# A change to a kernel

A Trainium2 kernel in raw Bass. Each change is traced through the code before it is run; then its result is given, and at the end why.

## The inputs

From the reference program:

~~~python
kernel_name = 'mk_xattn_ffn_d2_seqx_r8_28faa9'
~~~

The reference program's inputs, by name, type and shape:

~~~text
x: float32 [4, 512, 128]
ctx_1024: float32 [4, 77, 128]
mask_BxSxS2_ik0: int32 [4, 512, 77]
L0_xattn_fm_w: float32 [8, 8]
L0_xattn_fm_b: float32 [8]
L0_xattn_fc_w: float32 [128, 256]
L0_xattn_fc_b: float32 [128]
L0_ffn_gate_W: float32 [128, 8]
L0_ffn_W1: float32 [8, 128, 64]
L0_ffn_b1: float32 [8, 64]
L0_ffn_W2: float32 [8, 64, 128]
L0_ffn_b2: float32 [8, 128]
L0_ffn_Ws1: float32 [128, 64]
L0_ffn_bs1: float32 [64]
L0_ffn_Ws2: float32 [64, 128]
L0_ffn_bs2: float32 [128]
L0_ffn_route_scale: float32 []
L1_xattn_Wq: float32 [128, 128]
L1_xattn_bq: float32 [128]
L1_xattn_Wk: float32 [128, 128]
L1_xattn_bk: float32 [128]
L1_xattn_Wv: float32 [128, 128]
L1_xattn_bv: float32 [128]
L1_xattn_Wo: float32 [128, 128]
L1_xattn_bo: float32 [128]
L1_ffn_gate_w: float32 [8, 128]
L1_ffn_gate_up_w: float32 [8, 1024, 128]
L1_ffn_down_w: float32 [8, 128, 512]
~~~

## The kernel

This version passes the check below. Parts that the changes do not touch are left out, as marked.

~~~python
from contextlib import ExitStack
import concourse.bass as bass
from concourse import mybir
F32 = mybir.dt.float32
F32R = mybir.dt.float32r
BF16 = mybir.dt.bfloat16
I32 = mybir.dt.int32
ALU = mybir.AluOpType
ACT = mybir.ActivationFunctionType
AX = mybir.AxisListType
P = 128
NB, SEQ, D = 4, 512, 128
NI = SEQ // P
KEYS = 77
HEADS, HD, FD = 16, 8, 16
GH = 4
NG = HEADS // GH
GK = GH * KEYS
R = P // GH
E0, H0 = 8, 64
E1, F1 = 8, 512
NT = NB * NI
CH = 2
ROWS = NT * P
NBLK = CH * NT + E1 - 1
EPS = 1e-5
BIG = 3.0e38
SCALE = float(D) ** -0.5
UNUSED = -1.0e4
RING = 4
STEPS = NB * NG
def maxima(G, part):
    if part == 2:
        return [(NB - 1, n) for n in range(NI)] if G == 2 * NG - 1 else []
    if G < 2 * NG:
        b, n = G // NG + 1, NI * (G % NG) + 2 * part
    elif G < 3 * NG - 1:
        b, n = NB - 1, NI * (G % NG + 1) + 2 * part
    else:
        return []
    return [(b, n), (b, n + 1)]
TURN_MAX = {NG - 1: 1, 2 * NG - 1: 2, 3 * NG - 2: 3}
TURN_KEYS = {2: 1, NG: 2, 2 * NG + 1: 3}
TURN_XN = {1: 2, NG + 1: 3}
EARLY = 2
GR = 32
FC_ROW = 3 * E0 + 1
BR = 3 * GR
HOT_DVE = 27
VAL_DVE = 8
XR = 4
UNROLL = 8
PACK = 6
LOOP0 = 4
LOOP1 = LOOP0 + (NBLK - 1 - LOOP0) // UNROLL * UNROLL
def two_layer_kernel(nc, A, out):
    with ExitStack() as ctx:
        def sem(name):
            return ctx.enter_context(nc.semaphore(name))
        def sb(name, shape, dt=F32, at=ctx):
            return at.enter_context(nc.sbuf_tensor(name, shape, dt))
        ps = ctx.enter_context(nc.psum_tensor("ps", [P, 8, 512], F32))
        bank = [ps[:, i, :] for i in range(8)]
# ... lines 64 to 69 left out
        ident = sb("ident", [P, P])
# ... lines 71 to 77 left out
        W2 = pack1[:, E0 * H0 + H0 + E0:E0 * H0 + H0 + E0 + 4 * D].rearrange("p (c d) -> p c d", c=4)
        b1 = pack1[:, E0 * H0 + H0 + E0 + 4 * D:E0 * H0 + H0 + E0 + 4 * D + 4]
        Ws2 = sb("Ws2", [P, D])
# ... lines 81 to 83 left out
        b2s = sb("b2s", [BR, D], BF16)
# ... lines 85 to 110 left out
        l0 = ExitStack()
        qs = sb("qs", [P, NB, NG, SEQ], at=l0)
        qh = sb("qh", [P, 2, NG, SEQ], F32R, at=l0)
        kst = sb("kst", [P, NG, NB * KEYS + P - KEYS], at=l0)
        kb = sb("kb", [P, NB, NG, GK], F32R, at=l0)
        Vx = sb("Vx", [P, NB, NG * P], at=l0)
        ex = sb("ex", [P, RING, 2, SEQ], at=l0)
        oT = sb("oT", [P, 2, SEQ], at=l0)
        ctxT = sb("ctxT", [P, NB * KEYS], at=l0)
        pack0 = sb("pack0", [P, P + 2 + GH], at=l0)
# ... lines 121 to 126 left out
        KT = sb("KT", [P, NB * KEYS], at=l0)
        VT = sb("VT", [P, NB * KEYS], at=l0)
        mx = sb("mx", [P, 2, NI, HEADS], at=l0)
        mT = sb("mT", [HEADS, 2, SEQ], at=l0)
        rec = sb("rec", [P, 2, NI, GH], at=l0)
        on = sb("on", [P, 2, NI, HEADS * FD], at=l0)
        onT = sb("onT", [P, NI, 2, P], at=l0)
        l0.close()
        mlp = ExitStack()
        hraw = sb("hraw", [P, 2, SEQ], at=mlp)
        hg = sb("hg", [P, 2, 4, SEQ], at=mlp)
        hs = sb("hs", [P, 2, SEQ // 2], at=mlp)
        gT3 = sb("gT3", [BR, NB, SEQ], BF16, at=mlp)
        mlp.close()
        r_hot = sb("r_hot", [P, CH * NT, P], BF16)
        b_val = sb("b_val", [P, CH * NT, 2, NBLK], BF16)
        slots = ExitStack()
        b_hot = sb("b_hot", [P, CH * NT, NBLK], BF16, at=slots)
        slots.close()
        gl = sb("gl", [P, 2, F1])
        hh = sb("hh", [P, 2, F1])
        hhT = sb("hhT", [P, 2, 4, P])
        xg = sb("xg", [P, XR, D])
        xghi = sb("xghi", [P, 2, P], F32R)
        xglo = sb("xglo", [P, 2, P], F32R)
        yb = sb("yb", [P, 2, D])
        sc = sb("sc", [P, 2, NI, KEYS])
        scm = sb("scm", [P, 2, NI])
        pr = sb("pr", [P, NB, NI, KEYS])
        prT = sb("prT", [KEYS, 2, SEQ])
        srec = sb("srec", [P, 2, NI])
        uphi = sb("uphi", [P, E1 * 2 * F1], F32R)
        dnT = sb("dnT", [P, E1 * F1])
        onehot = sb("onehot", [P, CH, NT, E1])
        wgt = sb("wgt", [P, CH, NT])
        cnt = sb("cnt", [P, NT + 1, E1], BF16)
        lower = sb("lower", [P, P], BF16)
        onesb = sb("onesb", [P, P], BF16)
        before = sb("before", [P, E1, E1])
        iota_n = sb("iota_n", [P, E1, NT])
        iota_k = sb("iota_k", [P, NBLK])
        iota_r = sb("iota_r", [P, P], BF16)
        tile_q = sb("tile_q", [P, CH * NT], BF16)
        p_one = sb("p_one", [P, 1])
        pad_row = sb("pad_row", [P, NBLK])
        m_n = sb("m_n", [P, E1])
        m_cmp = sb("m_cmp", [P, E1, NT])
        m_nb = sb("m_nb", [P, E1])
        m_bb = sb("m_bb", [P, E1])
        m_ce = sb("m_ce", [P, E1])
        m_lt = sb("m_lt", [P, E1, E1])
        m_at = sb("m_at", [P, NT, E1])
        m_pos = sb("m_pos", [P, CH * NT])
        m_posi = sb("m_posi", [P, 3, CH * NT], I32)
# ... lines 181 to 192 left out
        xn_dram = nc.dram_tensor("xn_dram", (ROWS, D), F32, kind="Internal").ap()
        y_dram = nc.dram_tensor("y_dram", (CH * ROWS + NBLK * P, D), F32, kind="Internal").ap()
        XT3 = (5, 0, 5, 0)
        def load_sem(name):
            return sem("ld_" + name)
        ld_x = [load_sem(f"x{b}") for b in range(NB)]
        ld_l0, ld_ctx, ld_w, ld_small, ld_mask = (load_sem(n) for n in ("l0", "ctx", "w", "small", "mask"))
        ld_up = [load_sem(f"up{e}") for e in range(E1)]
        ld_dn = [load_sem(f"dn{e}") for e in range(E1)]
        stored = sem("stored")
        pool_ident, pool_const, pool_moe, pool_mask, pool_pad, pool_kb = (
            sem("pool_" + n) for n in ("ident", "const", "moe", "mask", "pad", "kb"))
        pool_rstd, pool_bias = sem("pool_rstd"), sem("pool_bias")
        dve_zero, pool_zero, pool_qh = sem("dve_zero"), sem("pool_zero"), sem("pool_qh")
        dve_link = sem("dve_link")
        dve_bz, pe_kz, act_kst, pe_vt, act_vx = (sem(n) for n in ("dve_bz", "pe_kz", "act_kst", "pe_vt", "act_vx"))
        pe_fold, dve_fold = sem("pe_fold"), sem("dve_fold")
        dve_mv, dve_xn, pe_xT, xT_ready = sem("dve_mv"), sem("dve_xn"), sem("pe_xT"), sem("act_xT")
        pe_z, act_qs = sem("pe_z"), sem("act_qs")
        pe_max, dve_max, pe_nmT, act_mT = (sem(n) for n in ("pe_max", "dve_max", "pe_nmT", "act_mT"))
        shifted = [[sem(f"shifted{h}{g}") for g in range(NG)] for h in range(2)]
        pe_sc, act_ex, pe_av, act_oT, pe_T, dve_on, pe_onT, act_onT, pe_fc = (
            sem(n) for n in ("pe_sc", "act_ex", "pe_av", "act_oT", "pe_T", "dve_on", "pe_onT", "act_onT", "pe_fc"))
        dve_x = sem("dve_x")
        pe_lg, act_lg, dve_g, pe_gT, dve_gT, pe_G, pe_h, act_h, dve_hg, pe_y = (
            sem(n) for n in ("pe_lg", "act_lg", "dve_g", "pe_gT", "dve_gT", "pe_G", "pe_h", "act_h", "dve_hg", "pe_y"))
        pe_s1, dve_s1, act_s1, pe_pT, act_pT, pe_o1 = (sem(n) for n in ("pe_s1", "dve_s1", "act_s1", "pe_pT", "act_pT", "pe_o1"))
        act_hi, dve_lo = sem("act_hi"), sem("dve_lo")
        dve_cnt, pe_rank, dve_hot, pe_inv, dve_idx = (sem(n) for n in ("dve_cnt", "pe_rank", "dve_hot", "pe_inv", "dve_idx"))
        pe_xg, dve_xg, pe_up, act_gl, dve_h, pe_hT, act_hT, pe_y1, dve_y1 = (
            sem(n) for n in ("pe_xg", "dve_xg", "pe_up", "act_gl", "dve_h", "pe_hT", "act_hT", "pe_y1", "dve_y1"))
        dve_posf, dve_bhot, dve_rhot, pool_rhot = (sem(n) for n in ("dve_posf", "dve_bhot", "dve_rhot", "pool_rhot"))
        dve_bval, act_bval, pool_bval = (sem(n) for n in ("dve_bval", "act_bval", "pool_bval"))
        xn_stored = sem("xn_stored")
        gathered = [sem(f"gathered{r}") for r in range(XR)]
        scattered = [sem("scattered0"), sem("scattered1")]
        y_loaded = [sem(f"y_loaded{b}") for b in range(NB)]
        act_y, dve_y, dve_out = sem("act_y"), sem("dve_y"), sem("dve_out")
        x_dram = A["x"].rearrange("b (p i) d -> b p i d", p=P)
        out_dram = out.rearrange("b (p i) d -> b p i d", p=P)
        mask_dram = A["mask_BxSxS2_ik0"].rearrange("b (p i) k -> b p i k", p=P)
        xn_rows = xn_dram.rearrange("(p n) d -> p n d", p=P)
        y_rows = y_dram[0:CH * ROWS, :].rearrange("(p c n) d -> p c n d", p=P, c=CH)
        def row(name):
            return A[name].rearrange("(a n) -> a n", a=1)
        def col(name):
            return A[name].rearrange("(n a) -> n a", a=1)
        def everywhere(name, n=P):
            return A[name].partition_broadcast(n)
        block = ctx.enter_context(nc.Block())
        N_SMALL = 8
        @block.sync
        def _(sp):
# ... lines 246 to 254 left out
            for u in range(2):
                sp.dma_start(Ws2[u * H0:u * H0 + H0, :], A["L0_ffn_Ws2"]).then_inc(ld_small, 16)
                sp.dma_start(bs1[u * H0:u * H0 + H0, :], col("L0_ffn_bs1")).then_inc(ld_small, 16)
            sp.dma_start(b2[:, :], A["pack3"]).then_inc(ld_small, 16)
            sp.dma_start(route_scale[:, :], A["L0_ffn_route_scale"].partition_broadcast(P)).then_inc(ld_small, 16)
            for b in range(NB):
                sp.dma_start(mask_i[:, b, :].rearrange("p (i k) -> p i k", i=NI), mask_dram[b]).then_inc(ld_mask, 16)
            def up_weights(e):
                sp.dma_start(uplo[:, 2 * F1 * e:2 * F1 * (e + 1)].bitcast(F32), A["up"][e]).then_inc(ld_up[e], 16)
# ... lines 264 to 288 left out
        def wide(ap, *shape):
            return ap.to_broadcast(list(shape))
        @block.gpsimd
        def _(g):
            link = [0]
            def ordered(ins):
                link[0] += 1
                ins.then_inc(pool_const, 1)
                g.wait_ge(pool_const, link[0])
            def band(t, pattern, mult, width, base=0):
                ordered(g.affine_select(out=t, in_=t, compare_op=ALU.is_ge, fill=0.0, base=base,
                                        pattern=pattern, channel_multiplier=mult))
                ordered(g.affine_select(out=t, in_=t, compare_op=ALU.is_ge, fill=0.0, base=width - 1 - base,
                                        pattern=[[-s, n] for s, n in pattern], channel_multiplier=-mult))
            def layernorm_rstd(k, b):
                g.wait_ge(dve_mv, k * NB + b + 1)
                ordered(g.tensor_scalar(rstd[:, b, :], mv[:, b, :, 1], EPS, None, ALU.add))
                g.tensor_tensor(rstd[:, b, :], rstd[:, b, :], neghalf[:, :], ALU.pow).then_inc(pool_rstd, 1)
            ordered(g.memset(ident[:, :], 1.0))
            band(ident[:, :], [[-1, P]], 1, 1)
            g.tensor_copy(identb[:, :], ident[:, :]).then_inc(pool_ident, 1)
            ordered(g.memset(neghalf[:, :], -0.5))
            g.memset(Vx[:, :, :], 0.0)
            g.memset(kst[:, :, NB * KEYS:], 0.0).then_inc(pool_zero, 1)
            def spread_keys(b, g0, g1):
                n = g1 - g0
                g.tensor_tensor(kb[:, b, g0:g1, :].bitcast(F32R).rearrange("p g (j k) -> p g j k", j=GH),
                                wide(kst[:, g0:g1, b * KEYS:(b + 1) * KEYS].unsqueeze(2), P, n, GH, KEYS),
                                wide(maskJ[:, :].unsqueeze(1).unsqueeze(3), P, n, GH, KEYS), ALU.mult).then_inc(pool_kb, 1)
            def round_queries(b, q):
                if b >= 2:
                    g.wait_ge(pe_max, HEADS * (b - 1))
                g.wait_ge(act_qs, NG * b + q + 1)
                g.tensor_copy(qh[:, b % 2, q, :], qs[:, b, q, :]).then_inc(pool_qh, 1)
# ... lines 323 to 379 left out
            def const(t, value=None, **iota):
                if value is not None:
                    ordered(g.memset(t, value))
                else:
                    ordered(g.iota(t, allow_small_or_imprecise_dtypes=True, **iota))
# ... lines 385 to 397 left out
            g.iota(pad_row[:, :], pattern=[[P, NBLK]], base=CH * ROWS + CH * NT, channel_multiplier=1,
                   allow_small_or_imprecise_dtypes=True).then_inc(pool_pad, 1)
            def gather(k):
                if k >= XR:
                    g.wait_ge(pe_xg, k - XR + 1)
                g.indirect_dma_start(xg[:, k % XR, :], None, xn_dram,
                                     bass.IndirectOffsetOnAxis(ap=src_row[:, k:k + 1], axis=0)).then_inc(gathered[k % XR], 16)
            def scatter(k):
                g.wait_ge(dve_y1, k + 1)
                g.indirect_dma_start(y_dram, bass.IndirectOffsetOnAxis(ap=dst_row[:, k:k + 1], axis=0),
                                     yb[:, k % 2, :], None).then_inc(scattered[k % 2], 16)
# ... lines 409 to 424 left out
        def _(v):
            link = [0]
            def step(ins):
                link[0] += 1
                ins.then_inc(dve_link, 1)
            def settle():
                v.wait_ge(dve_link, link[0])
            def layernorm_stats(b):
                for i in range(NI):
                    step(v.bn_stats(stats[:, b, i, :], x[:, b, i, :]))
                settle()
                for i in range(NI):
                    ins = v.bn_aggr(mv[:, b, i, :], stats[:, b, i, :])
                    if i < NI - 1:
                        step(ins)
                settle()
                ins.then_inc(dve_mv, 1)
            def layernorm_apply(k, b):
                v.wait_ge(pool_rstd, k * NB + b + 1)
                for i in range(NI):
                    v.tensor_scalar(xn[:, b, i, :], x[:, b, i, :], mv[:, b, i, 0:1], rstd[:, b, i:i + 1],
                                    ALU.subtract, ALU.mult).then_inc(dve_xn, 1)
            def first_best(t0, t1, src, best, onehot_):
                t, n = slice(t0, t1), t1 - t0
                def w(i):
                    return wide(r_m[:, i, t].unsqueeze(2), P, n, E0)
# ... lines 451 to 460 left out
            def second_best(t0, t1):
                t = slice(t0, t1)
                step(v.scalar_tensor_tensor(out=r_a[:, t, :], in0=r_o1[:, t, :], scalar=-BIG, in1=r_s[:, t, :],
                                            op0=ALU.mult, op1=ALU.add))
                settle()
                first_best(t0, t1, r_a, 2, r_o2)
            def best_weights(t0, t1):
                m, t = r_m, slice(t0, t1)
                step(v.tensor_tensor(m[:, 4, t], m[:, 0, t], m[:, 2, t], ALU.add))
                settle()
                step(v.reciprocal(m[:, 5, t], m[:, 4, t]))
                settle()
                step(v.tensor_tensor(m[:, 0, t], m[:, 0, t], m[:, 5, t], ALU.mult))
                step(v.tensor_tensor(m[:, 2, t], m[:, 2, t], m[:, 5, t], ALU.mult))
                settle()
            def max_of(b, n):
                g, i = divmod(n, NI)
                v.wait_ge(pe_max, HEADS * b + n + 1)
                if n == 0 and b >= 2:
                    v.wait_ge(pe_nmT, NG + b - 2)
                v.tensor_reduce(mx[:, b % 2, i, GH * g:GH * g + GH],
                                bank[4 + n % 2][:, 0:GK].rearrange("p (j k) -> p j k", j=GH), AX.X, ALU.max).then_inc(dve_max, 1)
            def normalise(G):
                b, g = divmod(G, NG)
                v.wait_ge(pe_T, G + 1)
                if b >= 2 and g == 0:
                    v.wait_ge(pe_onT, NI * (b - 1))
                o = bank[7].rearrange("p (i j r) -> p i j r", i=NI, j=GH)
                step(v.reciprocal(rec[:, G % 2, :, :], o[:, :, :, FD]))
                settle()
                v.tensor_tensor(on[:, b % 2, :, GH * FD * g:GH * FD * (g + 1)].rearrange("p i (j f) -> p i j f", j=GH),
                                o[:, :, :, 0:FD], wide(rec[:, G % 2, :, :].unsqueeze(3), P, NI, GH, FD),
                                ALU.mult).then_inc(dve_on, 1)
            def fold(n):
                v.wait_ge(pe_fold, n + 1)
                if n < 2:
                    v.tensor_scalar((KT, VT)[n][:, :], bank[4][:, 0:NB * KEYS], bqkv[:, 1 + n:2 + n], None, ALU.add).then_inc(dve_fold, 1)
                elif n < 4:
                    v.tensor_copy((keyA, keyc)[n - 2][:, :], bank[4][:, 0:NB * KEYS]).then_inc(dve_fold, 1)
                else:
                    v.wait_ge(ld_small, 16 * N_SMALL)
                    v.tensor_tensor(Vo[:, :, 0:D], bank[4][0:KEYS, :].rearrange("k (b d) -> k b d", b=NB),
                                    wide(bo[0:KEYS, :].unsqueeze(1), KEYS, NB, D), ALU.add).then_inc(dve_fold, 1)
            def gate_scores(part, t0, t1):
                t = slice(t0, t1)
                v.wait_ge(act_lg, part + 1)
                step(v.tensor_scalar(r_s[:, t, :], r_s[:, t, :], 1.0, None, ALU.add))
                settle()
                step(v.reciprocal(r_s[:, t, :], r_s[:, t, :]))
                settle()
                step(v.tensor_scalar(r_s[:, t, :], r_s[:, t, :], route_scale[:, 0:1], None, ALU.mult))
                settle()
            def gate_parts(t0, t1):
                t, n = slice(t0, t1), t1 - t0
                step(v.tensor_tensor(r_o1[:, t, :], r_o1[:, t, :], wide(r_m[:, 0, t].unsqueeze(2), P, n, E0), ALU.mult))
                step(v.tensor_tensor(r_o2[:, t, :], r_o2[:, t, :], wide(r_m[:, 2, t].unsqueeze(2), P, n, E0), ALU.mult))
                settle()
                step(v.tensor_tensor(g3r[:, t, :], r_o1[:, t, :], r_o2[:, t, :], ALU.add))
                settle()
                v.wait_ge(pool_moe, 1)
# ... lines 521 to 529 left out
            def attention_out(b):
                v.wait_ge(pe_fc, b + 1)
                v.tensor_tensor(x[:, b, :, :].rearrange("p i d -> p (i d)"), bank[0 if b == NB - 2 else 7],
                                x[:, b, :, :].rearrange("p i d -> p (i d)"), ALU.add).then_inc(dve_x, 1)
                v.wait_ge(dve_x, b + 1)
                layernorm_stats(b)
            v.memset(ex[P // 2:P, 0:RING // 2, :, :], 0.0).then_inc(dve_zero, 1)
# ... lines 537 to 559 left out
                    v.wait_ge(ld_x[NB - 1], 16)
                    layernorm_stats(NB - 1)
                if g == 0 and b + 2 < NB:
                    layernorm_apply(0, b + 2)
                if b == NB - 1:
                    fold(g)
                if b >= 2 and g == 0 and G < STEPS:
                    attention_out(b - 2)
                if b >= 2 and g == 1 and G < STEPS:
                    layernorm_apply(1, b - 2)
                if G == STEPS - 3:
                    gate_scores(0, 0, NI)
                    first_best(0, NI, r_s, 0, r_o1)
                if G == STEPS - 2:
                    second_best(0, NI)
                    best_weights(0, NI)
                if G == STEPS - 1:
                    gate_parts(0, NI)
            def copy_gates(b):
                v.wait_ge(pe_gT, b + 1)
                v.tensor_copy(gT3[:, b, :], bank[7 if b >= 2 else 5].bitcast(BF16)[0:BR, 0:SEQ]).then_inc(dve_gT, 1)
            def gated(b, c):
                n = 4 * b + c
                if c == 0 and b >= 2:
                    v.wait_ge(pe_y, b - 1)
                v.wait_ge(act_h, 5 * b + c + 1)
                v.wait_ge(pe_G, n + 1)
                v.tensor_tensor(hg[:, b % 2, c, :], hraw[:, n % 2, :], bank[3 + n % 2], ALU.mult).then_inc(dve_hg, 1)
            def moe_out(b):
                v.wait_ge(pe_y, b + 1)
                xs = x[:, b, :, :].rearrange("p (a i) d -> p a (i d)", a=2)
                v.tensor_tensor(xs, ps[:, 5:7, 0:2 * D], xs, ALU.add).then_inc(dve_x, 1)
                v.wait_ge(dve_x, NB + b + 1)
                layernorm_stats(b)
            def low_weights(e):
                cols = slice(2 * F1 * e, 2 * F1 * (e + 1))
                v.wait_ge(act_hi, e + 1)
                v.tensor_tensor(uplo[:, cols], uplo[:, cols].bitcast(F32), uphi[:, cols].bitcast(F32), ALU.subtract)\
                    .then_inc(dve_lo, 1)
            normalise(STEPS - 2)
            copy_gates(0)
            fold(NG)
            normalise(STEPS - 1)
            gated(0, 0)
            gate_scores(1, NI, 2 * NI)
            first_best(NI, 2 * NI, r_s, 0, r_o1)
            gated(0, 1)
            attention_out(2)
            second_best(NI, 2 * NI)
            gated(0, 2)
            best_weights(NI, 2 * NI)
            gated(0, 3)
            layernorm_apply(1, 2)
            gate_parts(NI, 2 * NI)
            attention_out(3)
            copy_gates(1)
# ... lines 616 to 624 left out
            copy_gates(2)
            moe_out(0)
            for c in range(4):
                gated(2, c)
            layernorm_apply(2, 0)
            low_weights(0)
            low_weights(1)
            moe_out(1)
            copy_gates(3)
            for c in range(4):
# ... lines 635 to 637 left out
            low_weights(3)
            moe_out(2)
            def softmax_shift(b):
                v.wait_ge(pe_s1, b + 1)
# ... lines 642 to 645 left out
                step(v.tensor_tensor(s, bank[1 + b % 2][:, 0:NI * KEYS].rearrange("p (i k) -> p i k", i=NI),
                                     maskb[:, b, :].rearrange("p (i k) -> p i k", i=NI), ALU.add))
                settle()
                step(v.tensor_reduce(scm[:, b % 2, :], s, AX.X, ALU.max))
# ... lines 650 to 652 left out
            def attention1_out(b):
                v.wait_ge(pe_o1, b + 1)
                o = ps[:, 6:8, 0:2 * (D + 1)].rearrange("p a (i d) -> p a i d", i=2)
                step(v.reciprocal(srec[:, b % 2, :].rearrange("p (a i) -> p a i", a=2), o[:, :, :, D]))
                settle()
                for t in range(NI):
                    ins = v.scalar_tensor_tensor(out=x[:, b, t, :], in0=o[:, t // 2, t % 2, 0:D], scalar=srec[:, b % 2, t:t + 1],
                                                 in1=x[:, b, t, :], op0=ALU.mult, op1=ALU.add)
                    if t < NI - 1:
                        step(ins)
                ins.then_inc(dve_x, 1)
                settle()
                v.wait_ge(dve_x, 2 * NB + b + 1)
                layernorm_stats(b)
            softmax_shift(0)
# ... lines 668 to 693 left out
            best_weights(0, NT)
            v.tensor_tensor(cnt[:, 0:NT, :], r_o1[:, :, :], r_o2[:, :, :], ALU.add).then_inc(dve_cnt, 1)
            step(v.tensor_copy(onehot[:, 0, :, :], r_o1[:, :, :]))
            step(v.tensor_copy(onehot[:, 1, :, :], r_o2[:, :, :]))
# ... lines 698 to 767 left out
            def split_xg(k, s):
                v.wait_ge(pe_xg, k + 1)
                v.tensor_copy(xghi[:, s, :], bank[7][:, 0:P]).then_inc(dve_xg, 1)
                v.wait_ge(dve_xg, 2 * k + 1)
                v.tensor_tensor(xglo[:, s, :], bank[7][:, 0:P], xghi[:, s, :].bitcast(F32), ALU.subtract).then_inc(dve_xg, 1)
            def gate_up(k, s, first=False):
                v.wait_ge(act_gl, k + 1)
                if not first:
                    v.wait_ge(pe_hT, k - 1)
                v.tensor_tensor(hh[:, s, :], gl[:, s, :], bank[2 + s], ALU.mult).then_inc(dve_h, 1)
            def copy_y(k, s, first=False):
                v.wait_ge(pe_y1, k + 1)
                if not first:
                    v.wait_ge(scattered[s], 8 * k - 8 * s)
                v.tensor_copy(yb[:, s, :], bank[6][:, 0:D]).then_inc(dve_y1, 1)
            def block_step(k, s, first=False):
                split_xg(k + 1, 1 - s)
                copy_y(k - 2, s, first)
                gate_up(k, s)
# ... lines 787 to 800 left out
            for b in range(NB):
                v.wait_ge(y_loaded[b], 16)
                for i in range(NI):
                    v.scalar_tensor_tensor(out=x[:, b, i, :], in0=yc[:, b, 0, i, :], scalar=wgt[:, 0, b * NI + i:b * NI + i + 1],
                                           in1=x[:, b, i, :], op0=ALU.mult, op1=ALU.add).then_inc(dve_y, 1)
                v.wait_ge(dve_y, (b + 1) * NI)
                v.wait_ge(act_y, (b + 1) * NI)
                v.tensor_tensor(x[:, b, :, :], x[:, b, :, :], yc[:, b, 1, :, :], ALU.add).then_inc(dve_out, 1)
        @block.scalar
        def _(s):
            def copy_xT(k, b, src):
                s.wait_ge(pe_xT, k * NB + b + 1)
                s.activation(xnT[:, b, :], src, ACT.Copy).then_inc(xT_ready, 1)
            s.wait_ge(ld_l0, 16)
            s.activation(warm[:, 0:1], fmb, ACT.Exp)
            s.wait_ge(dve_bz, 1)
            s.wait_ge(pe_kz, 1)
            def keys(g):
                s.activation(kst[:, g, 0:NB * KEYS], bank[3 + g][:, 0:NB * KEYS], ACT.Exp, bias=bz[:, 0:1], scale=sgn)\
                    .then_inc(act_kst, 1)
            def copy_vx(b):
                s.wait_ge(pe_vt, b + 1)
                s.activation(Vx[0:KEYS, b, :], bank[6 if b == 0 else 7][0:KEYS, :], ACT.Copy).then_inc(act_vx, 1)
            def queries(b, g0, n):
                s.wait_ge(pe_z, b + 1)
                s.activation(qs[:, b, g0:g0 + n, :], ps[:, g0:g0 + n, :], ACT.Exp, bias=bz[:, 0:1], scale=sgn).then_inc(act_qs, n)
            def copy_mT0(g):
                s.wait_ge(pe_nmT, g + 1)
                if g >= 2:
                    s.wait_ge(shifted[0][g - 2], 16)
                s.activation(mT[0:GH, g % 2, :], bank[7][0:GH, :], ACT.Copy, scale=-1.0).then_inc(act_mT, 1)
            def copy_mT(b):
                s.wait_ge(pe_nmT, NG + b)
                if b <= 2:
                    s.wait_ge(shifted[0][NG - 1 if b == 1 else NG - 2], 16)
                s.activation(mT[:, b % 2, :], bank[4][0:HEADS, :], ACT.Copy, scale=-1.0).then_inc(act_mT, 1)
            def copy_oT(G):
                s.wait_ge(pe_av, G + 1)
                if G >= 2:
                    s.wait_ge(pe_T, G - 1)
                s.activation(oT[:, G % 2, :], bank[6], ACT.Copy).then_inc(act_oT, 1)
            def copy_onT(b, pair):
                s.wait_ge(pe_onT, b * NI + 2 * pair + 2)
                s.activation(onT[:, 2 * pair:2 * pair + 2, :, :].rearrange("p i a t -> p (i a t)"),
                             bank[7], ACT.Copy).then_inc(act_onT, 2)
            for g in range(NG - 1):
                keys(g)
# ... lines 848 to 859 left out
            def gate_exp(part, t0, t1):
                s.wait_ge(pe_lg, part + 1)
                s.activation(r_s[:, t0:t1, :],
                             bank[5 if part < EARLY else 0][:, t0 * E0:t1 * E0].rearrange("p (i e) -> p i e", i=t1 - t0),
                             ACT.Exp, scale=-1.0).then_inc(act_lg, 1)
            for G in range(STEPS):
# ... lines 866 to 872 left out
                if G < STEPS:
                    for h in range(2):
# ... lines 875 to 878 left out
                        if p >= RING:
                            s.wait_ge(pe_av, (p - RING) // 2 + 1)
                        s.activation(ex[0:KEYS, p % RING, :, :], ps[0:KEYS, 2 * h:2 * h + 2, :], ACT.Exp, scale=SCALE).then_inc(act_ex, 1)
                if G < 2:
                    copy_mT0(2 + G)
# ... lines 884 to 892 left out
                    copy_onT(b - 1, g - 2)
                if G == STEPS - 5:
                    copy_xT(1, 0, bank[5])
                if G == STEPS - 4:
                    gate_exp(0, 0, NI)
                if G == STEPS - 2:
                    copy_xT(1, 1, bank[5])
                if G == STEPS - 1:
                    gate_exp(1, NI, 2 * NI)
            s.wait_ge(ld_small, 16 * N_SMALL)
            def high_weights(e):
                cols = slice(2 * F1 * e, 2 * F1 * (e + 1))
                s.wait_ge(ld_up[e], 16)
                s.activation(uphi[:, cols], uplo[:, cols].bitcast(F32), ACT.Copy).then_inc(act_hi, 1)
            def gelu0(b, c):
                n = 5 * b + c
                s.wait_ge(pe_h, n + 1)
                if c < 4:
                    m = 4 * b + c
                    if m >= 2:
                        s.wait_ge(dve_hg, m - 1)
                    s.activation(hraw[:, m % 2, :], bank[1 + n % 2], ACT.Gelu, bias=b1[:, c:c + 1]).then_inc(act_h, 1)
                else:
                    if b >= 2:
                        s.wait_ge(pe_y, b - 1)
                    s.activation(hs[:, b % 2, :], bank[1 + n % 2][:, 0:SEQ // 2], ACT.Gelu, bias=bs1[:, 0:1]).then_inc(act_h, 1)
            for b in range(NB):
                for c in range(5):
                    gelu0(b, c)
                    if b == 0 and c == 0:
                        copy_oT(STEPS - 1)
                    if b == 0 and c in (2, 3):
                        copy_onT(NB - 1, c - 2)
                    if b == 1 and c in (0, 1):
                        copy_xT(1, EARLY + c, bank[0])
                    if b == 1 and c == 4:
                        gate_exp(EARLY, EARLY * NI, NT)
                if b < NB - 1:
                    high_weights(2 * b)
                    high_weights(2 * b + 1)
            def softmax_exp(b):
                s.wait_ge(dve_s1, b + 1)
                s.activation(pr[:, b], sc[:, b % 2], ACT.Exp, scale=-SCALE).then_inc(act_s1, 1)
            def copy_probs(b):
                s.wait_ge(pe_pT, b + 1)
                if b >= 2:
                    s.wait_ge(pe_o1, b - 1)
                s.activation(prT[:, b % 2, :], bank[3][0:KEYS, :], ACT.Copy).then_inc(act_pT, 1)
            copy_xT(2, 0, bank[0])
            high_weights(6)
            copy_xT(2, 1, bank[0])
            high_weights(7)
            softmax_exp(0)
            copy_probs(0)
            copy_xT(2, 2, bank[0])
            softmax_exp(1)
            copy_probs(1)
            copy_xT(2, 3, bank[0])
            softmax_exp(2)
            copy_xT(3, 0, bank[XT3[0]])
            copy_probs(2)
            softmax_exp(3)
            copy_xT(3, 1, bank[XT3[1]])
            copy_probs(3)
            copy_xT(3, 2, bank[XT3[2]])
            copy_xT(3, 3, bank[XT3[3]])
            s.wait_ge(dve_g, EARLY + 2)
            s.activation(r_s[:, :, :], r_a[:, :, :], ACT.Exp).then_inc(act_lg, 1)
            s.wait_ge(dve_bhot, 1)
            s.activation(b_val[:, :, 1, :], b_hot[:, :, :], ACT.Copy, scale=p_one[:, 0:1]).then_inc(act_bval, 1)
            def gelu(k, s_, first=False):
                s.wait_ge(pe_up, k + 1)
                if not first:
                    s.wait_ge(dve_h, k - 1)
                s.activation(gl[:, s_, :], bank[s_], ACT.Gelu).then_inc(act_gl, 1)
            def copy_hT(k, s_, first=False):
                s.wait_ge(pe_hT, k + 1)
                if not first:
                    s.wait_ge(pe_y1, k - 1)
                s.activation(hhT[:, s_, :, :].rearrange("p c t -> p (c t)"), bank[4], ACT.Copy).then_inc(act_hT, 1)
            gelu(0, 0, first=True)
            for k in range(1, LOOP0):
                gelu(k, k % 2, first=k < 2)
# ... lines 976 to 985 left out
            for b in range(NB):
                s.wait_ge(y_loaded[b], 16)
                for i in range(NI):
                    s.activation(yc[:, b, 1, i, :], yc[:, b, 1, i, :], ACT.Copy,
                                 scale=wgt[:, 1, b * NI + i:b * NI + i + 1]).then_inc(act_y, 1)
        @block.tensor
        def _(pe):
            def mm(out_, lhsT, rhs, start=True, stop=True):
                return pe.matmul(out_, lhsT, rhs, start=start, stop=stop, skip_group_check=True)
            def transpose_xn(k, b, dst):
                for i in range(NI):
                    pe.wait_ge(dve_xn, (k * NB + b) * NI + i + 1)
                    ins = pe.transpose(dst[:, i * P:(i + 1) * P], xn[:, b, i, :], ident[:, :])
                ins.then_inc(pe_xT, 1)
            def spread(src, cols, n, bank0):
                for g in range(NG):
                    ins = mm(bank[bank0 + g][:, 0:n], Wz[R * g:R * g + R, :], src[R * g:R * g + R, cols])
                return ins
            def turn_keys(b, dst):
                for g in range(NG):
                    ins = pe.transpose(dst[0:KEYS, g * P:(g + 1) * P], kst[:, g, b * KEYS:(b + 1) * KEYS], ident[:, :])
                ins.then_inc(pe_vt, 1)
            def queries(b):
                pe.wait_ge(xT_ready, b + 1)
                if b == 1:
                    pe.wait_ge(act_qs, NG)
                elif b >= 2:
                    pe.wait_ge(act_ex, 2 * (NG * (b - 2) + 3))
                spread(xnT[:, b, :], slice(0, SEQ), SEQ, 0).then_inc(pe_z, 1)
            def fill(n):
                for _ in range(n):
                    mm(bank[7], identb[:, :], wide(identb[:, :].unsqueeze(1), P, 4, P))
            def max_job(b, n):
# ... lines 1019 to 1028 left out
                if k >= 2:
                    pe.wait_ge(dve_max, k - 1)
                mm(bank[4 + n % 2][:, 0:GK], qh[:, b % 2, g, i * P:(i + 1) * P], kb[:, b, g, :]).then_inc(pe_max, 1)
            def turn_max0(g):
                pe.wait_ge(dve_max, NI * (g + 1))
                if g >= 1:
                    pe.wait_ge(act_mT, g)
                for i in range(NI):
                    ins = pe.transpose(bank[7][0:GH, i * P:(i + 1) * P], mx[:, 0, i, GH * g:GH * g + GH], ident[:, :])
                ins.then_inc(pe_nmT, 1)
            def turn_max(b):
                pe.wait_ge(dve_max, HEADS * (b + 1))
                for i in range(NI):
                    ins = pe.transpose(bank[4][0:HEADS, i * P:(i + 1) * P], mx[:, b % 2, i, :], ident[:, :])
                ins.then_inc(pe_nmT, 1)
# ... lines 1044 to 1057 left out
            def values(G):
                b, g = divmod(G, NG)
                pe.wait_ge(act_ex, 2 * G + 2)
                if g == 0:
                    pe.wait_ge(act_vx, b + 1)
                if G >= 1:
                    pe.wait_ge(act_oT, G)
                for j in range(GH):
                    ins = mm(bank[6][R * j:R * j + R, :], Vx[:, b, g * P + R * j:g * P + R * j + R],
                             ex[:, (2 * G + j // 2) % RING, j % 2, :])
                ins.then_inc(pe_av, 1)
            def turn_values(G):
# ... lines 1070 to 1081 left out
                if 2 <= b < NB and g == 1:
                    pe.wait_ge(dve_x, b - 1)
                for i in range(NI):
                    ins = pe.transpose(bank[7][:, i * P:(i + 1) * P], oT[:, G % 2, i * P:(i + 1) * P], ident[:, :])
                ins.then_inc(pe_T, 1)
            def turn_on(b, pair, dst):
                for i in range(2):
                    for a in range(2):
                        at = (2 * i + a) * P
                        ins = pe.transpose(dst[:, at:at + P], on[:, b % 2, 2 * pair + i, a * P:(a + 1) * P], ident[:, :])
                ins.then_inc(pe_onT, 2)
            def project(b, dst):
                pe.wait_ge(ld_w, 16)
                pe.wait_ge(pool_bias, 1)
                pe.wait_ge(act_onT, (b + 1) * NI)
                for i in range(NI):
                    for a in range(2):
                        mm(dst[:, i * D:(i + 1) * D], onT[:, i, a, :], fcT[:, a, :], a == 0, False)
                    ins = mm(dst[:, i * D:(i + 1) * D], wide(onecol[:, 0:1], BR, P), b2s[:, :], False, True)
                ins.then_inc(pe_fc, 1)
            def gate_logits(b, last, dst):
                pe.wait_ge(ld_small, 16 * N_SMALL)
                pe.wait_ge(xT_ready, NB + b + 1)
                for i in range(NI):
                    at = (b * NI + i) * E0
                    ins = mm(dst[:, at:at + E0], xnT[:, b, i * P:(i + 1) * P], gate0)
                if last:
                    ins.then_inc(pe_lg, 1)
# ... lines 1110 to 1128 left out
            pe.wait_ge(ld_ctx, 16)
            spread(ctxT, slice(0, NB * KEYS), NB * KEYS, 3).then_inc(pe_kz, 1)
            fill(2)
            transpose_xn(0, 0, bank[0])
# ... lines 1133 to 1153 left out
            for G in range(STEPS):
# ... lines 1155 to 1184 left out
                if G in TURN_XN:
                    if G == 1:
                        pe.wait_ge(act_mT, NG)
                    else:
                        pe.wait_ge(dve_on, G - 1)
                    transpose_xn(0, TURN_XN[G], bank[7])
# ... lines 1191 to 1204 left out
            def turn_gates(b):
                pe.wait_ge(dve_g, min(b, EARLY) + 1)
                if b == 0:
                    pe.wait_ge(act_lg, EARLY)
                elif b == 2:
                    pe.wait_ge(dve_x, NB)
                else:
                    pe.wait_ge(dve_gT, b)
                dst = bank[7 if b >= 2 else 5].bitcast(BF16)
                for i in range(NI):
                    ins = pe.transpose(dst[0:BR, i * P:(i + 1) * P],
                                       g3[:, b * NI + i].rearrange("p t c -> p (t c)"), identb[:, :])
                ins.then_inc(pe_gT, 1)
            def hidden(b, c):
                n = 5 * b + c
                if n >= 2:
                    pe.wait_ge(act_h, n - 1)
                if c < 4:
                    ins = mm(bank[1 + n % 2], W1[:, c * P:(c + 1) * P], xnT[:, b, :])
                else:
                    for u in range(2):
                        ins = mm(bank[1 + n % 2][u * H0:u * H0 + H0, 0:SEQ // 2], Ws1,
                                 xnT[:, b, u * (SEQ // 2):(u + 1) * (SEQ // 2)])
                ins.then_inc(pe_h, 1)
            def spread_gates(b, c):
                m = 4 * b + c
                if c == 0:
                    pe.wait_ge(dve_gT, b + 1)
                if m == 1:
                    pe.wait_ge(dve_fold, NG + 1)
                if m >= 2:
                    pe.wait_ge(dve_hg, m - 1)
                mm(bank[3 + m % 2], selG[:, c, :], gT3[:, b, :]).then_inc(pe_G, 1)
            def moe_out(p):
                pe.wait_ge(dve_hg, 4 * p + 4)
                pe.wait_ge(act_h, 5 * p + 5)
                if p >= 1:
                    pe.wait_ge(dve_x, NB + p)
                for i in range(NI):
                    o = bank[5 + i // 2][:, i % 2 * D:(i % 2 + 1) * D]
                    tok = slice(i * P, (i + 1) * P)
                    half = slice(i // 2 * H0, i // 2 * H0 + H0)
                    for c in range(4):
                        mm(o, hg[:, p % 2, c, tok], W2[:, c, :], c == 0, False)
                    mm(o, hs[half, p % 2, i % 2 * P:(i % 2 + 1) * P], Ws2[half, :], False, False)
                    ins = mm(o, gT3[:, p, tok], b2s[:, :], False, True)
                ins.then_inc(pe_y, 1)
            pe.wait_ge(pool_moe, 1)
            pe.wait_ge(ld_small, 16 * N_SMALL)
            pe.wait_ge(act_ex, 2 * STEPS)
            hidden(0, 0)
            values(STEPS - 1)
            turn_values(STEPS - 2)
            hidden(0, 1)
            turn_gates(0)
            fold(NG)
            turn_values(STEPS - 1)
            hidden(0, 2)
            spread_gates(0, 0)
            pe.wait_ge(act_onT, (NB - 1) * NI)
            project(NB - 2, bank[0])
            spread_gates(0, 1)
            hidden(0, 3)
            pe.wait_ge(dve_on, STEPS)
            turn_on(NB - 1, 0, bank[7])
            spread_gates(0, 2)
            hidden(0, 4)
            pe.wait_ge(act_onT, (NB - 1) * NI + 2)
            turn_on(NB - 1, 1, bank[7])
            spread_gates(0, 3)
            project(NB - 1, bank[7])
            hidden(1, 0)
            turn_gates(1)
            pe.wait_ge(dve_x, NB - 1)
            transpose_xn(1, EARLY, bank[0])
            hidden(1, 1)
            spread_gates(1, 0)
            hidden(1, 2)
            spread_gates(1, 1)
            pe.wait_ge(xT_ready, NB + EARLY + 1)
            transpose_xn(1, NB - 1, bank[0])
            hidden(1, 3)
            spread_gates(1, 2)
            hidden(1, 4)
            spread_gates(1, 3)
            pe.wait_ge(xT_ready, 2 * NB)
            for e in range(EARLY, NB):
                gate_logits(e, e == NB - 1, bank[0])
            moe_out(0)
            for b in range(2, NB):
                for c in range(5):
                    hidden(b, c)
                    if c == 1:
                        turn_gates(b)
                    if c == 2:
                        spread_gates(b, 0)
                    if c >= 2:
                        spread_gates(b, c - 1)
                if b == NB - 1:
                    pe.wait_ge(act_lg, EARLY + 1)
                    transpose_xn(2, 0, bank[0])
                moe_out(b - 1)
            def scores1(b):
                pe.wait_ge(xT_ready, 2 * NB + b + 1)
                if b < 2:
                    pe.wait_ge(act_h, 5 * NB)
                else:
                    pe.wait_ge(dve_s1, b - 1)
                for i in range(NI):
                    o = bank[1 + b % 2][:, i * KEYS:(i + 1) * KEYS]
                    ins = mm(o, xnT[:, b, i * P:(i + 1) * P], keyA[:, b * KEYS:(b + 1) * KEYS])
                ins.then_inc(pe_s1, 1)
            def turn_xn2(b):
                pe.wait_ge(xT_ready, 2 * NB + b)
                transpose_xn(2, b, bank[0])
            def turn_probs(b):
                pe.wait_ge(act_s1, b + 1)
                if b >= 1:
                    pe.wait_ge(act_pT, b)
                else:
                    pe.wait_ge(dve_hg, 4 * NB)
                for i in range(NI):
                    ins = pe.transpose(bank[3][0:KEYS, i * P:(i + 1) * P], pr[:, b, i, :], ident[:, :])
                ins.then_inc(pe_pT, 1)
            def values1(b):
                pe.wait_ge(act_pT, b + 1)
                pe.wait_ge(pool_mask, 1)
                pe.wait_ge(dve_x, 2 * NB + b)
                for t in range(NI):
                    pair, i = divmod(t, 2)
                    ins = mm(bank[6 + pair][:, i * (D + 1):(i + 1) * (D + 1)],
                             prT[:, b % 2, t * P:(t + 1) * P], Vo[:, b, :])
                ins.then_inc(pe_o1, 1)
            def turn_xn3(b):
                pe.wait_ge(xT_ready, 3 * NB + max(b - 1, 0))
                transpose_xn(3, b, bank[XT3[b]])
            def expert_logits(b):
                pe.wait_ge(xT_ready, 3 * NB + b + 1)
                for i in range(NI):
                    at = (b * NI + i) * E1
                    ins = mm(bank[4][:, at:at + E1], xnT[:, b, i * P:(i + 1) * P], gate1)
                if b == NB - 1:
                    ins.then_inc(pe_lg, 1)
            scores1(0)
            turn_xn2(1)
            moe_out(NB - 1)
            scores1(1)
            turn_probs(0)
            turn_xn2(2)
            scores1(2)
            values1(0)
            turn_probs(1)
            turn_xn2(3)
            scores1(3)
            values1(1)
            turn_xn3(0)
            turn_probs(2)
            values1(2)
            turn_xn3(1)
            expert_logits(0)
            turn_probs(3)
            values1(3)
            turn_xn3(2)
            expert_logits(1)
            turn_xn3(3)
            expert_logits(2)
            expert_logits(3)
            pe.wait_ge(dve_x, 3 * NB)
            pe.wait_ge(pool_pad, 1)
            pe.wait_ge(dve_cnt, 1)
            rank = bank[6][:, 0:(NT + 1) * E1]
            mm(rank, lower[:, :], cnt[:, :, :].rearrange("p t e -> p (t e)"), True, False)
            for t in range(NT):
                left = NT - t
                ins = mm(rank[:, (t + 1) * E1:].rearrange("p (t e) -> p t e", e=E1), onesb[:, :],
                         wide(cnt[:, t:t + 1, :], P, left, E1), False, t == NT - 1)
            ins.then_inc(pe_rank, 1)
            pe.wait_ge(dve_bval, 1)
            pe.wait_ge(pool_bval, 1)
            pe.wait_ge(act_bval, 1)
            for n in range(CH * NT):
                if n < HOT_DVE:
                    pe.wait_ge(dve_rhot, n + 1)
                else:
                    pe.wait_ge(pool_rhot, n - HOT_DVE + 1)
                ins = mm(bank[7][:, 0:2 * NBLK], r_hot[:, n, :], b_val[:, n, :, :].rearrange("p a k -> p (a k)"),
                         n == 0, n == CH * NT - 1)
            ins.then_inc(pe_inv, 1)
            def turn_xg(k, r, first=False):
                pe.wait_ge(gathered[r], (k - r) * (16 // XR) + 16)
                if not first:
                    pe.wait_ge(dve_xg, 2 * k)
                pe.transpose(bank[7][:, 0:P], xg[:, r, :], ident[:, :]).then_inc(pe_xg, 1)
            def experts(k):
                packed = pe.value_load(blk_es[0:1, bass.ds(k, 1)], min_val=0, max_val=E1 ** PACK - 1)
                return [((packed // E1 ** j) % E1) * F1 for j in range(PACK)]
            def up(k, s, e, first=False):
                pe.wait_ge(dve_xg, 2 * k + 2)
                if not first:
                    pe.wait_ge(dve_h, k - 1)
                for a in range(2):
                    o = bank[2 * a + s]
                    cols = bass.ds(e * 2 + a * F1, F1)
                    mm(o, xghi[:, s, :], uphi[:, cols], True, False)
                    mm(o, xghi[:, s, :], uplo[:, cols], False, False)
                    ins = mm(o, xglo[:, s, :], uphi[:, cols], False, True)
                ins.then_inc(pe_up, 1)
            def turn_h(k, s, first=False):
                pe.wait_ge(dve_h, k + 1)
                if not first:
                    pe.wait_ge(act_hT, k)
                for c in range(4):
                    ins = pe.transpose(bank[4][:, c * P:(c + 1) * P], hh[:, s, c * P:(c + 1) * P], ident[:, :])
                ins.then_inc(pe_hT, 1)
            def down(k, s, e, first=False):
                pe.wait_ge(act_hT, k + 1)
                if not first:
                    pe.wait_ge(dve_y1, k)
                for c in range(4):
                    ins = mm(bank[6][:, 0:D], hhT[:, s, c, :], dnT[:, bass.ds(e + c * P, P)], c == 0, c == 3)
                ins.then_inc(pe_y1, 1)
            def block_step(k, j, e, e2, first=False):
                s = j % 2
                up(k, s, e)
                turn_xg(k + 1, (j + 1) % XR)
                down(k - 2, s, e2, first)
                turn_h(k - 1, 1 - s)
# ... lines 1432 to 1464 left out
_INS = ["x", "ctx_1024", "mask_BxSxS2_ik0", "L0_ffn_Ws2", "L0_ffn_bs1", "L0_ffn_route_scale", "L1_xattn_bo"]
# ... lines 1466 to 1496 left out
def kernel(**inputs):
# ... lines 1498 to 1507 left out
    for name, a in laid.items():
# ... lines 1509 to 1512 left out
        aps[name] = nc.dram_tensor(f"in_{name}_dram", a.shape, _mybir.dt.from_np(a.dtype), kind="ExternalInput").ap()
    out = nc.dram_tensor("out_0_dram", (NB, SEQ, D), F32, kind="ExternalOutput").ap()
# ... lines 1515 to 1518 left out
~~~

## The check

Each version is built for the chip and then run in the instruction-level simulator with its race detector on. The run must end, and the outputs must be finite and agree with the reference within bounds. A version can fail by a data race, a semaphore race, a deadlock, NaN or inf, wrong values, a read of memory that it has not written, or a refusal by the build. The simulator fills memory that was never written with NaN and refuses most reads of bytes that still belong to an earlier tile. The race detector takes semaphore waits and drains, with what follows from them, as order. Queue order serves between TensorE's matmuls and transposes, except in the row-tile case below; on another engine it does not order a compute instruction's write after an earlier compute instruction's read, whatever the distance. It also counts as data races, when nothing orders them, two engines on one PSUM bank and 32-partition quadrant, reads included; two matmuls from different row tiles of one tiling mode into one bank and quadrant; and two Pool instructions in which different Q7 cores both read or both write the same 16 partitions, the cores being counted from each operand's start partition. A wait on an engine's compute instruction covers its earlier compute instructions. Most reads of SBUF or PSUM bytes last written under another tensor's name are refused, padding included.

## Change 1, to the kernel above

~~~diff
--- before.py
+++ after.py
@@ -153,6 +153,7 @@
         sc = sb("sc", [P, 2, NI, KEYS])
         scm = sb("scm", [P, 2, NI])
         pr = sb("pr", [P, NB, NI, KEYS])
+        yT = sb("yT", [P, SEQ])
         prT = sb("prT", [KEYS, 2, SEQ])
         srec = sb("srec", [P, 2, NI])
         uphi = sb("uphi", [P, E1 * 2 * F1], F32R)
@@ -217,6 +218,7 @@
         pe_lg, act_lg, dve_g, pe_gT, dve_gT, pe_G, pe_h, act_h, dve_hg, pe_y = (
             sem(n) for n in ("pe_lg", "act_lg", "dve_g", "pe_gT", "dve_gT", "pe_G", "pe_h", "act_h", "dve_hg", "pe_y"))
         pe_s1, dve_s1, act_s1, pe_pT, act_pT, pe_o1 = (sem(n) for n in ("pe_s1", "dve_s1", "act_s1", "pe_pT", "act_pT", "pe_o1"))
+        pe_half, pe_yT, act_yT = sem("pe_half"), sem("pe_yT"), sem("act_yT")
         act_hi, dve_lo = sem("act_hi"), sem("dve_lo")
         dve_cnt, pe_rank, dve_hot, pe_inv, dve_idx = (sem(n) for n in ("dve_cnt", "pe_rank", "dve_hot", "pe_inv", "dve_idx"))
         pe_xg, dve_xg, pe_up, act_gl, dve_h, pe_hT, act_hT, pe_y1, dve_y1 = (
@@ -581,14 +583,18 @@
             def gated(b, c):
                 n = 4 * b + c
                 if c == 0 and b >= 2:
-                    v.wait_ge(pe_y, b - 1)
+                    v.wait_ge(pe_yT, b - 1)
                 v.wait_ge(act_h, 5 * b + c + 1)
                 v.wait_ge(pe_G, n + 1)
                 v.tensor_tensor(hg[:, b % 2, c, :], hraw[:, n % 2, :], bank[3 + n % 2], ALU.mult).then_inc(dve_hg, 1)
             def moe_out(b):
                 v.wait_ge(pe_y, b + 1)
-                xs = x[:, b, :, :].rearrange("p (a i) d -> p a (i d)", a=2)
-                v.tensor_tensor(xs, ps[:, 5:7, 0:2 * D], xs, ALU.add).then_inc(dve_x, 1)
+                if b < NB - 1:
+                    xs = x[:, b, :, :].rearrange("p i d -> p (i d)")
+                    v.tensor_tensor(xs, bank[6], xs, ALU.add).then_inc(dve_x, 1)
+                else:
+                    xs = x[:, b, :, :].rearrange("p (a i) d -> p a (i d)", a=2)
+                    v.tensor_tensor(xs, ps[:, 5:7, 0:2 * D], xs, ALU.add).then_inc(dve_x, 1)
                 v.wait_ge(dve_x, NB + b + 1)
                 layernorm_stats(b)
             def low_weights(e):
@@ -914,9 +920,16 @@
                     s.activation(hraw[:, m % 2, :], bank[1 + n % 2], ACT.Gelu, bias=b1[:, c:c + 1]).then_inc(act_h, 1)
                 else:
                     if b >= 2:
-                        s.wait_ge(pe_y, b - 1)
+                        s.wait_ge(pe_yT, b - 1)
                     s.activation(hs[:, b % 2, :], bank[1 + n % 2][:, 0:SEQ // 2], ACT.Gelu, bias=bs1[:, 0:1]).then_inc(act_h, 1)
+            def copy_yT(p):
+                s.wait_ge(pe_yT, p + 1)
+                if p >= 1:
+                    s.wait_ge(pe_y, p)
+                s.activation(yT[:, :], bank[5], ACT.Copy).then_inc(act_yT, 1)
             for b in range(NB):
+                if b >= 2:
+                    copy_yT(b - 2)
                 for c in range(5):
                     gelu0(b, c)
                     if b == 0 and c == 0:
@@ -939,6 +952,7 @@
                     s.wait_ge(pe_o1, b - 1)
                 s.activation(prT[:, b % 2, :], bank[3][0:KEYS, :], ACT.Copy).then_inc(act_pT, 1)
             copy_xT(2, 0, bank[0])
+            copy_yT(NB - 2)
             high_weights(6)
             copy_xT(2, 1, bank[0])
             high_weights(7)
@@ -1249,6 +1263,26 @@
                     mm(o, hs[half, p % 2, i % 2 * P:(i % 2 + 1) * P], Ws2[half, :], False, False)
                     ins = mm(o, gT3[:, p, tok], b2s[:, :], False, True)
                 ins.then_inc(pe_y, 1)
+            def moe_out_T(p):
+                pe.wait_ge(dve_hg, 4 * p + 4)
+                pe.wait_ge(act_h, 5 * p + 5)
+                if p >= 1:
+                    pe.wait_ge(act_yT, p)
+                lower, upper = slice(0, H0), slice(H0, 2 * H0)
+                mm(bank[5], W2[:, 0, :], hg[:, p % 2, 0, :], True, False)
+                mm(bank[5][:, 0:SEQ // 2], Ws2[lower, :], hs[lower, p % 2, :], False, False).then_inc(pe_half, 1)
+                for c in range(1, 4):
+                    mm(bank[5], W2[:, c, :], hg[:, p % 2, c, :], False, False)
+                mm(bank[5], b2s[:, :], gT3[:, p, :], False, False)
+                pe.wait_ge(pe_half, p + 1)
+                mm(bank[5][:, SEQ // 2:SEQ], Ws2[upper, :], hs[upper, p % 2, :], False, True).then_inc(pe_yT, 1)
+            def turn_y(p):
+                pe.wait_ge(act_yT, p + 1)
+                if p >= 1:
+                    pe.wait_ge(dve_x, NB + p)
+                for i in range(NI):
+                    ins = pe.transpose(bank[6][:, i * P:(i + 1) * P], yT[:, i * P:(i + 1) * P], ident[:, :])
+                ins.then_inc(pe_y, 1)
             pe.wait_ge(pool_moe, 1)
             pe.wait_ge(ld_small, 16 * N_SMALL)
             pe.wait_ge(act_ex, 2 * STEPS)
@@ -1290,10 +1324,12 @@
             pe.wait_ge(xT_ready, 2 * NB)
             for e in range(EARLY, NB):
                 gate_logits(e, e == NB - 1, bank[0])
-            moe_out(0)
+            moe_out_T(0)
             for b in range(2, NB):
                 for c in range(5):
                     hidden(b, c)
+                    if c == 0:
+                        turn_y(b - 2)
                     if c == 1:
                         turn_gates(b)
                     if c == 2:
@@ -1303,7 +1339,7 @@
                 if b == NB - 1:
                     pe.wait_ge(act_lg, EARLY + 1)
                     transpose_xn(2, 0, bank[0])
-                moe_out(b - 1)
+                moe_out_T(b - 1)
             def scores1(b):
                 pe.wait_ge(xT_ready, 2 * NB + b + 1)
                 if b < 2:
@@ -1347,6 +1383,7 @@
                     ins.then_inc(pe_lg, 1)
             scores1(0)
             turn_xn2(1)
+            turn_y(NB - 2)
             moe_out(NB - 1)
             scores1(1)
             turn_probs(0)
~~~

### Trace

1. Hunks in order.
- SBUF: `yT` [P, 512] F32, 2048 bytes per partition, placed between `pr` and `prT`; every later tensor moves up.
- Semaphores: `pe_half`, `pe_yT`, `act_yT`.
- Vector `gated`: the wait guarding `hg` moves from `pe_y` to `pe_yT`. `moe_out(b)` for b<3 reads bank 6 only; for b=3 it still reads banks 5 and 6.
- Scalar: the `hs` guard moves to `pe_yT`. `copy_yT(p)` copies bank 5 to `yT`, at the head of b=2 and b=3 and after `copy_xT(2, 0, ...)`.
- Tensor: `moe_out_T(p)` fills bank 5 as [d, token], and `turn_y(p)` transposes `yT` into bank 6. Calls replace `moe_out(0..2)`; `turn_y` follows `hidden(2,0)`, `hidden(3,0)` and `turn_xn2(1)`.

2. Shapes. `mm(bank[5], W2[:, 0, :], hg[:, p % 2, 0, :])` has K=128, M=128, N=512: one full bank. `Ws2[lower, :]` [64,128] with `hs[lower]` [64,256] writes columns 0:256. `hidden(b,4)` puts tokens u*256 onward on partitions u*64 onward, so lower holds tokens 0..255 and upper 256..511; the column slices agree. `b2s` [96,128] with `gT3[:, p, :]` [96,512] pairs BF16 with BF16. All operands start at partition 0 or 64, lhsT and rhs alike.

3. Accumulation flags. The first matmul has start=True over all 512 columns and sets all bits of bank 5. Every later one has start=False and adds, the half-width ones on their own columns. No second start falls inside the group. The sum holds four W2 terms, the shared expert for each half, and the bias term once, as before.

4. Do the two row tiles collide in bank 5? The lower matmul (rows 0-63) and upper one (rows 64-127) share a tiling mode, bank and quadrants. The lower increments `pe_half`, and `pe.wait_ge(pe_half, p + 1)` stands before the upper: values 1, 2, 3. From upper of p-1 to lower of p stands `pe.wait_ge(act_yT, p)`, reached only after `copy_yT(p-1)` waited for `pe_yT` p. `moe_out(3)` uses lower in bank 5; it waits `dve_x` 7, which follows `pe_y` 3, which follows `act_yT` 3. No pair is left open.

5. Bank 5 before p=0: `turn_gates(1)` wrote it and `copy_gates(1)` read it. `spread_gates(1,0)` waits `dve_gT` 2 earlier on the queue. The Scalar gate logits there were read by `act_lg` 2, waited in `turn_gates(0)`. For p=1 and 2, `act_yT` p covers the Scalar read. `turn_gates(2)` and (3) use bank 7.

6. Bank 6. `turn_y(0)` follows `values(15)`, whose Scalar read was awaited by `turn_values(15)`, assuming its left-out wait on `act_oT`; the old `moe_out(0)` needed that too and came earlier. `turn_y(1)` waits `dve_x` 5 (moe_out(0)'s read), `turn_y(2)` waits 6, and `moe_out(3)` waits 7. Vector reads after `pe_y` b+1. Only TensorE and VectorE meet here.

7. Does `yT` get overwritten under a transpose? `copy_yT(1)` waits `pe_y` 1 and `copy_yT(2)` waits `pe_y` 2, each on the last transpose of the previous round. The reader waits `act_yT` p+1. All of `yT` is written under its name before any read.

8. `hg` and `hs` reuse. `gated(2,0)` writes hg[0] after `pe_yT` 1; that increment is on the last matmul of `moe_out_T(0)`, which covers the earlier ones. `gated(3,0)` waits for 2. `gelu0(2,4)` and `gelu0(3,4)` write `hs` after 1 and 2. The upper matmul, the last `hs` reader, carries the increment itself.

9. Deadlock, b=2: Scalar stops at `copy_yT(0)` until `pe_yT` 1. TensorE's `moe_out_T(0)` needs `act_h` 5 and `dve_hg` 4, both old; its predecessors need `copy_xT` from b=1, which precedes `copy_yT(0)`. Then `hidden(2,0)` needs `act_h` 9, and `turn_y(0)` needs only `act_yT` 1. Vector's `moe_out(0)` gets `pe_y` 1 before `gated(2,0)`; `turn_gates(2)`, needed by `copy_gates(2)`, waits for `dve_x` 4, not for this round.

10. b=3: `copy_yT(1)` needs `pe_yT` 2 and `pe_y` 1. `moe_out_T(1)` needs `dve_hg` 8, `act_h` 10, `act_yT` 1: all past. `hidden(3,0)` needs `act_h` 14, issued in b=2. `turn_y(1)` needs `dve_x` 5, from before `gated(2,*)`. Vector `moe_out(1)` takes `pe_y` 2, then `copy_gates(3)` takes `turn_gates(3)`, later on the TensorE queue with no opposing wait.

11. Tail: `moe_out_T(2)` needs `act_h` 15, `dve_hg` 12, `act_yT` 2. Scalar's `copy_xT(2,0)` needs the transpose issued before it, then `copy_yT(2)` gets `pe_yT` 3. TensorE runs `scores1(0)`, `turn_xn2(1)`, `turn_y(2)`. Could `turn_xn2(1)` need a normalisation that Vector issues after `moe_out(2)`, now blocked on `turn_y(2)`? The left-out three lines before `low_weights(3)` lie ahead of `moe_out(2)`, where the b=2 pattern has gated, `layernorm_apply`, `low_weights`. Three lines fit that exactly, but the line is not visible. No printed line contradicts it. `moe_out(3)` follows, with `dve_x` 7 from Vector `moe_out(2)`.

12. Result layout. The transpose puts token rows of chunk i at bank 6 columns i*128 + d, and `xs` flattens "(i d)" the same way. b=3 keeps the two-bank view with the old producer. The local names `lower, upper` live inside `moe_out_T`, so the later `mm(rank, lower[:, :], ...)` still sees the tensor.

13. Moved addresses, from the base of `l0`. `pr` ends at 38016, so `yT` is 38016-40064, inside `qh` half 0 (32768-40960) and above `mlp` (ends 26624). `qh` was last read by max jobs long before. `uphi` moves to 44192-76960, now over the first 2336 bytes of `Vx` (batches 0 and 1), written only at e=7. Its e=2 slice enters batch 0 of `kb`, dead since early max jobs. `dnT` moves to 76960-93344 over `Vx` and `ex`; its load waits are left out. Before, it already reached Vx batch 3 and ex slot 2, both read until `values(15)`, so a single wait would still serve; per-slice waits cannot be checked. The printed constants and `m_` tensors end near 98656, still inside `ex` (ends 99200).

14. Space: the closed `l0` stack reaches about 124536 bytes; the stack that grows by 2048 reaches about 98656 plus left-out tensors, so it likely stays below that peak. Semaphores come to roughly 130, under the 256 on the core, of which some are reserved.

15. Weighing. No fault was found on printed lines. The riskiest new access is the upper-row matmul into bank 5 beside the lower one, closed by `pe.wait_ge(pe_half, p + 1)`. What remains is the shifted overlay of `dnT` and the left-out Vector lines. The forecast is that the version passes.

Verdict before the run: it passes the check (chance of passing: 82 in 100).

### Result

The version passed the check. It also gave the right result on a Trainium2 chip.

## Why change 1 passed

A near version failed with a data race:

~~~text
PsumBankConflict: PSUM bank conflict (core 0): PE WRITE(ps) and the earlier PE WRITE(ps) both use PSUM bank 5, partitions 0-31, and nothing orders them: the earlier instruction is PE instruction #507 and engine PE is only synchronized with PE instructions through #489. PSUM collision: two Tensor Engine matmuls from different row tiles (stationary operands at SBUF partitions 0 and 64, tiling mode 64x128) write the same PSUM bank quadrant (partitions 0-127 and 0-127) without ordering. The PE array runs different row tiles of one tiling mode concurrently; on trn2 this is NRT error 1004 (PSUM_COLLISION) at 4 or more fp32 columns per matmul and silently wrong sums at 1-2 columns.
[cut]
~~~

From that version to this one:

~~~diff
--- before.py
+++ after.py
@@ -219,5 +219,5 @@
             sem(n) for n in ("pe_lg", "act_lg", "dve_g", "pe_gT", "dve_gT", "pe_G", "pe_h", "act_h", "dve_hg", "pe_y"))
         pe_s1, dve_s1, act_s1, pe_pT, act_pT, pe_o1 = (sem(n) for n in ("pe_s1", "dve_s1", "act_s1", "pe_pT", "act_pT", "pe_o1"))
-        pe_yT, act_yT = sem("pe_yT"), sem("act_yT")
+        pe_half, pe_yT, act_yT = sem("pe_half"), sem("pe_yT"), sem("act_yT")
         act_hi, dve_lo = sem("act_hi"), sem("dve_lo")
         dve_cnt, pe_rank, dve_hot, pe_inv, dve_idx = (sem(n) for n in ("dve_cnt", "pe_rank", "dve_hot", "pe_inv", "dve_idx"))
@@ -1269,10 +1269,12 @@
                 if p >= 1:
                     pe.wait_ge(act_yT, p)
-                for c in range(4):
-                    mm(bank[5], W2[:, c, :], hg[:, p % 2, c, :], c == 0, False)
-                for u in range(2):
-                    half = slice(u * H0, u * H0 + H0)
-                    mm(bank[5][:, u * (SEQ // 2):(u + 1) * (SEQ // 2)], Ws2[half, :], hs[half, p % 2, :], False, False)
-                mm(bank[5], b2s[:, :], gT3[:, p, :], False, True).then_inc(pe_yT, 1)
+                lower, upper = slice(0, H0), slice(H0, 2 * H0)
+                mm(bank[5], W2[:, 0, :], hg[:, p % 2, 0, :], True, False)
+                mm(bank[5][:, 0:SEQ // 2], Ws2[lower, :], hs[lower, p % 2, :], False, False).then_inc(pe_half, 1)
+                for c in range(1, 4):
+                    mm(bank[5], W2[:, c, :], hg[:, p % 2, c, :], False, False)
+                mm(bank[5], b2s[:, :], gT3[:, p, :], False, False)
+                pe.wait_ge(pe_half, p + 1)
+                mm(bank[5][:, SEQ // 2:SEQ], Ws2[upper, :], hs[upper, p % 2, :], False, True).then_inc(pe_yT, 1)
             def turn_y(p):
                 pe.wait_ge(act_yT, p + 1)
~~~

The place most likely to break is bank 5 inside `moe_out_T`. The lower half, `Ws2[lower, :]`, has its stationary operand at partition 0 with 64 rows; the upper, `Ws2[upper, :]`, at partition 64. These are two row tiles of one tiling mode, and both write all four quadrants of bank 5, though in disjoint columns. The rule comes from the message and the Trainium skill's PSUM page: queue order does not separate row tiles, and software must synchronise them.

Here the lower matmul carries `.then_inc(pe_half, 1)`, and `pe.wait_ge(pe_half, p + 1)` stands directly before the upper one. With one increment per call, the values 1, 2 and 3 can only mean that this round's lower matmul has completed. The four matmuls between them give the wait something to overlap.

The near version ran both halves back to back in `for u in range(2)` with no semaphore. Its message names exactly that: stationary operands at partitions 0 and 64, tiling mode 64x128, bank 5, PE synchronised only through #489 while the earlier writer is #507. The pair is likely u=0 and u=1 of one call. Across calls, `pe.wait_ge(act_yT, p)` orders the old upper before the next lower.

The trace in hindsight. The forecast was right, and step 4 decided it, naming the row-tile pair and the wait that orders it. Steps 6 and 11 rested on left-out lines (`turn_values`, the three Vector lines before `low_weights(3)`), step 13 on the unseen `dnT` load waits, and step 14 on an incomplete total. The pass settles these for the checker: no deadlock in the tail, no race on the moved addresses, and space enough.

To carry over. When a sum is regrouped so that matmuls of one tiling mode with stationary operands at partitions 0 and 64 write one PSUM bank and quadrant, check for a semaphore wait or an explicit drain between each such pair, even where their columns are disjoint.
